# A change to a kernel

A Trainium2 kernel in Tile for eight cores. Each change is traced through the code before it is run; then its result is given, and at the end why.

## The reference

~~~python
import numpy as np
import jax
import jax.numpy as jnp
def _softmax(x, axis=-1):
    return jax.nn.softmax(x, axis=axis)
def _gelu(x):
    return jax.nn.gelu(x, approximate=True)
def _silu(x):
    return jax.nn.silu(x)
def _sigmoid(x):
    return jax.nn.sigmoid(x)
def _layernorm(x, axis=-1, eps=1e-05):
    m = jnp.mean(x, axis=axis, keepdims=True)
    v = jnp.var(x, axis=axis, keepdims=True)
    return (x - m) / jnp.sqrt(v + eps)
def _scatter_add(tgt, idx, src, axis=0):
    return tgt.at[idx].add(src)
def _segment_sum(src, seg, n):
    return jax.ops.segment_sum(src, seg, n)
kernel_name = 'mk_rec_standalone_d1_rec_r8_c379e7'
def setup_float32(seed: int=0):
    np.random.seed(seed)
    _w = jnp.asarray
    def _rec_inputs():
        import jax
        import jax.numpy as jnp
        _rk = jax.random.key(0)
        r_x = -0.000292821 + 1.00034 * jax.random.normal(jax.random.fold_in(_rk, 1), (512, 64, 32), jnp.float32)
        return r_x
    r_x = _rec_inputs()
    def _L0_rec_setup():
        import jax, jax.numpy as jnp
        import numpy as np
        B, F, E = (256, 64, 32)
        H1, H2 = (64, 64)
        def _cin_layer(x0, hidden, W, b, n_fields, h_prev):
            Wr = W.reshape(W.shape[0], n_fields, h_prev)
            z = jnp.einsum('ofh,bef,beh->boe', Wr, x0, hidden) + b[:, None]
            return jax.nn.relu(z)
        key = jax.random.key(0)
        k_x, k_w1, k_b1, k_w2, k_b2 = jax.random.split(key, 5)
        x = jax.random.normal(k_x, (B, F, E), dtype=jnp.float32)
        lim1 = float(np.sqrt(6.0 / (F * F + 2 * H1)))
        W1 = jax.random.uniform(k_w1, (2 * H1, F * F), jnp.float32, -lim1, lim1)
        b1 = jnp.zeros((2 * H1,), jnp.float32)
        lim2 = float(np.sqrt(6.0 / (F * H1 + H2)))
        W2 = jax.random.uniform(k_w2, (H2, F * H1), jnp.float32, -lim2, lim2)
        b2 = jnp.zeros((H2,), jnp.float32)
        return {'x': x, 'W1': W1, 'b1': b1, 'W2': W2, 'b2': b2}
    _L0_rec_all = _L0_rec_setup()
    _L0_rec_in = {k: v for k, v in _L0_rec_all.items() if k in ('W1', 'b1', 'W2', 'b2')}
    del _L0_rec_all
    return {'r_x': r_x, 'L0_rec_W1': _L0_rec_in['W1'], 'L0_rec_b1': _L0_rec_in['b1'], 'L0_rec_W2': _L0_rec_in['W2'], 'L0_rec_b2': _L0_rec_in['b2']}
def reference_float32(r_x, L0_rec_W1, L0_rec_b1, L0_rec_W2, L0_rec_b2):
    import jax
    import jax.numpy as jnp
    def _L0_rec_ref(x, W1, b1, W2, b2):
        import jax, jax.numpy as jnp
        import numpy as np
        B, F, E = (256, 64, 32)
        H1, H2 = (64, 64)
        def _cin_layer(x0, hidden, W, b, n_fields, h_prev):
            Wr = W.reshape(W.shape[0], n_fields, h_prev)
            z = jnp.einsum('ofh,bef,beh->boe', Wr, x0, hidden) + b[:, None]
            return jax.nn.relu(z)
        x0 = jnp.transpose(x, (0, 2, 1))
        z1 = _cin_layer(x0, x0, W1, b1, F, F)
        direct1, nxt = (z1[:, :H1, :], z1[:, H1:, :])
        hidden1 = jnp.transpose(nxt, (0, 2, 1))
        z2 = _cin_layer(x0, hidden1, W2, b2, F, H1)
        out = jnp.concatenate([direct1, z2], axis=1)
        return jnp.sum(out, axis=-1)
    y = _L0_rec_ref(r_x, L0_rec_W1, L0_rec_b1, L0_rec_W2, L0_rec_b2)
    return y
_drawn_inputs = setup_float32
def setup_float32(seed=0):
    import zlib
    import numpy as np
    out = dict(_drawn_inputs(seed))
    spreads = {'L0_rec_b1': (0.0, 0.1), 'L0_rec_b2': (0.0, 0.1)}
    factors = {}
    for name, (base, spread) in spreads.items():
        noise = np.random.default_rng([zlib.crc32(name.encode()), seed]).standard_normal(out[name].shape)
        drawn = base * np.exp(spread * noise) if base else spread * noise
        out[name] = jnp.asarray(drawn.astype(out[name].dtype))
    for name, factor in factors.items():
        out[name] = (out[name] * factor).astype(out[name].dtype)
    return out
def setup_inputs():
    return {k: jnp.asarray(v).astype(jnp.bfloat16) for k, v in setup_float32(0).items()}
def reference(**inputs):
    out = reference_float32(**{k: v.astype(jnp.float32) for k, v in inputs.items()})
    return jax.tree.map(lambda v: v.astype(jnp.bfloat16), out)
~~~

## The kernel

This version passes the check below.

~~~python
import numpy as np
import ml_dtypes
import concourse.bass as bass
from concourse import mybir
ALU = mybir.AluOpType
AF = mybir.ActivationFunctionType
BF = mybir.dt.bfloat16
F32 = mybir.dt.float32
X_AX = mybir.AxisListType.X
SQ_UV = []
P_UV = [(0, 1), (0, 2), (0, 3), (1, 2), (1, 3), (2, 3)]
SIZES = (16, 16, 16, 16)
NC_ = len(SIZES)
OFF = [sum(SIZES[:c]) for c in range(NC_)]
NP_ = 2 * len(P_UV)
NS = 2 * len(SQ_UV) + 5
L1, L2, L3, LD = NS - 5, NS - 3, NS - 2, NS - 1
NT = NP_ + NS
JMIN = min(v for _, v in P_UV)
NJ = 4 - JMIN
SQ_NAMES = [f"sq{u}{v}{k}" for u, v in SQ_UV for k in range(2)] + ["L1a", "L1b", "L2", "L34", "D"]
ORDER = """
    x0zm x0a w1:a i2 xs2 idn EH xs1 S_small EF x0b S_L1 ni Ex2 a0_D:p xs3 Ex6 Vx2:v Ey3 w2 pmisc Vx6:v Ex5 Vy3:a
    Ex1 Vx5:a pr0_23:v Ex4 Vx1:a Ey2 Vx4:v Ex0 Vy2:a gp_13:p gp_23:v Ey1 Ex7 Xa_2 Vx0:a gp_01:v gp_12:p Ex3
    gp_02:v Tp4 Vy1:a Y_2 gp_03:v g_L2:p Tp0 Wp4:a pr0_13:v Xb_2 Tp2 g_L3:p Wp0:a z1_0_p231 pr0_02:v Xb_3
    z1_0_p230 pr0_01:p Vx7:a z1_0_p130 z1_0_p131 Wp2:v x0_1 Vx3:a z1_0_p020 TL2 z1_0_p021 pr0_03:v x0_2 s0_2 s0_0
    WL2:v Xa_3 a0_L34 z1_0_p030 g_L1:v Y_3 z1_0_p011 a0_L1a pr0_12:v Tq0 z1_0_p010 a0_L1b Xa_1 z1_0_L34 z1_0_p121
    Wq0:a Y_1 z1_0_p120 a0_L2 z1_0_L1a x0_3 z1_0_L1b Td pr2_13:v pr2_03:p z1_0_p031 Wd z1_0_L2 Xb_1 pr2_02:v
    z1_0_D T2 z1_2_p130 r1_0 pr2_01:v z1_2_p020 z1_2_p131 W2:a pr2_23:v Eh0_2 bc2 Eh0_3 a2_D:v Vh0_2:a Eh0_0
    pr2_12:v Eh0_1 Vh0_3:a z1_2_p230 Vh0_0:v Vh0_1:a z1_2_p011 z1_2_p120 a1_D:v s2_2 Q0_2:p Q0_5:v z1_2_p231
    a2_L34 s2_0 a2_L2 z1_2_p031 Q0_7:v a2_L1a z1_2_D z1_2_p010 a2_L1b z1_2_L34 z1_2_L1a Q0_1:v z1_2_p021 z1_2_L1b
    z1_2_p030 z1_2_L2 z1_2_p121 pr3_23:v s1_2 r1_2 pr3_02:p Q0_3:v s1_0 z1_1_D a1_L34 hs_2 z1_3_p231 a1_L1b
    z1_3_p230 Q0_4:v z1_1_L34 a1_L2 z1_1_L1b a1_L1a pr1_02:p z1_1_L2 a3_D:v s3_0 pr1_13:v z1_1_L1a a3_L1b s3_2
    hl_2 pr1_12:v a3_L1a z1_1_p131 pr1_23:v a3_L2 z1_1_p130 pr1_03:p z1_1_p121 a3_L34 z1_1_p021 pr3_13:v
    z1_1_p231 z1_1_p230 pr3_01:v z1_1_p120 z1_1_p020 Q0_0:v z1_3_p021 z1_3_L1b pr3_03:p z1_3_D z1_1_p030
    z1_1_p031 pr1_01:v z1_3_p010 z1_3_L1a Q0_6:v z1_1_p011 z1_1_p010 z2_0_2 pr3_12:p r1_1 Q2_3:v z1_3_L2 hs_1
    z1_3_p131 z2_0_5 Q2_2:v z1_3_p020 Q2_7:p z1_3_p130 z1_3_p121 Q2_6:v z1_3_p031 z1_3_p120 hl_1 z1_3_p030
    z1_3_p011 Q2_5:v z1_3_L34 z2_0_7 r1_3 z2_0_3 Q2_4:v hs_3 z2_0_1 z2_0_6 Q2_0:v Q2_1:p z2_0_4 z2_2_6 Q1_6:v
    z2_0_0 hl_3 z2_2_2 r2_0 Q1_1:v z2_2_4 z2_2_3 z2_2_7 Q1_3:v z2_1_6 Q1_2:p z2_2_1 Q1_0:v z2_2_5 z2_1_3 Q1_4:v
    z2_1_0 z2_1_1 Q3_2:v z2_1_4 z2_2_0 Q3_4:v z2_3_2 r2_2 Q3_0:p z2_1_2 Q3_6:v z2_3_4 Q1_7:v s1 z2_3_6 Q3_3:v s1c
    z2_1_7 Q3_7:p Q1_5:v z2_3_0 z2_3_3 Q3_5:v z2_1_5 Q3_1:v r2_1 z2_3_5 red_1 z2_3_1 red_0 z2_3_7 red_2 r2_3
""".split()
def input_shard_spec():
    return {"r_x": (("core_a", "core_b", "hbm"), None, None)}
def _pairs():
    sq = [[(8 * a + u + 4 * k, 4 * b + v) for a in range(8) for b in range(16)] for u, v in SQ_UV for k in range(2)]
    l1 = [(4 * k + u, 32 + 4 * kk + u) for u in range(4) for k in range(8) for kk in range(8)]
    l2 = [(32 * g + 4 * k + u, 32 * g + 16 + 4 * kk + u)
          for g in range(2) for u in range(4) for k in range(4) for kk in range(4)]
    l3 = [(16 * g + 4 * k + u, 16 * g + 8 + 4 * kk + u)
          for k in range(2) for u in range(4) for g in range(4) for kk in range(2)]
    l4 = [(8 * g + u, 8 * g + u + 4) for u in range(4) for g in range(8)]
    return sq + [l1[:128], l1[128:], l2, l3 + l4]
def _tables():
    c = np.zeros((128, LD, 64), np.float32)
    for t, prs in enumerate(_pairs()):
        for p, (f, h) in enumerate(prs):
            c[p, t, f] = -1
            c[p, t, h] = -1
    e = np.zeros((128, 4, 16), np.float32)
    for p in range(128):
        for g in range(4):
            e[p, g, 4 * g + p // 32] = 1
    return np.concatenate([c.reshape(128, LD * 64), e.reshape(128, 64)], 1).astype(ml_dtypes.bfloat16)
def _ap(t, off, dims):
    base = t[:, 0:1]
    return bass.AP(base.tensor, base.offset + off, [list(base.ap[0])] + [list(d) for d in dims])
def kernel(tc, ins, outs):
    nc = tc.nc
    x, W1, b1, W2, b2 = (ins[k] for k in ("r_x", "L0_rec_W1", "L0_rec_b1", "L0_rec_W2", "L0_rec_b2"))
    out = outs[0]
    ni_tab = nc.inline_tensor(_tables(), name="ni_tab")
    W = [32 * n for n in SIZES]
    xs = {c: nc.dram_tensor(f"xs{c}", (64, W[c]), BF) for c in range(1, NC_)}
    hs = {c: nc.dram_tensor(f"hs{c}", (64, W[c]), BF) for c in range(1, NC_)}
    DV, PL, AC, PE, SP = nc.vector, nc.gpsimd, nc.scalar, nc.tensor, nc.sync
    ENG = {"a": AC, "v": DV, "p": PL, "s": SP}
    with (
        tc.sbuf_pool(name="one", bufs=1) as one,
        tc.sbuf_pool(name="p3", bufs=3) as p3,
        tc.sbuf_pool(name="qp", bufs=11) as qp,
        tc.psum_pool(name="pa", bufs=5) as pa,
        tc.psum_pool(name="pz", bufs=3) as pz,
        tc.manual_schedule(),
    ):
        x0 = one.tile([128, 2048], BF, name="x0")
        x0z = one.tile([128, W[0]], BF, name="x0z")
        w1 = one.tile([128, 4096], BF, name="w1")
        w2 = one.tile([64, 512], BF, name="w2")
        w2m = one.tile([128, 256], BF, name="w2m")
        X = [one.tile([128, 8, W[c]], BF, name=f"X{c}") for c in range(NC_)]
        Y = [one.tile([128, NJ, W[c]], BF, name=f"Y{c}") for c in range(NC_)]
        ni = one.tile([128, LD + 1, 64], BF, name="ni")
        bb = one.tile([128, 2], BF, name="bb")
        bias = one.tile([128, 2], F32, name="bias")
        idn = one.tile([128, 128], BF, name="idn")
        i2 = one.tile([128, 64], BF, name="i2")
        EF = one.tile([128, 8, 128], BF, name="EF")
        EH = one.tile([128, 4, 128], BF, name="EH")
        S = one.tile([128, LD, 128], BF, name="S")
        wg = one.tile([128, NT - 1, 128], BF, name="wg")
        w1t = one.tile([128, NT, 128], BF, name="w1t")
        w2t = one.tile([128, 8, 256], BF, name="w2t")
        R1 = one.tile([128, 2048], BF, name="R1")
        S2 = one.tile([128, 32], F32, name="S2")
        b2r = one.tile([1, 64], BF, name="b2r")
        ones = one.tile([1, 128], BF, name="ones")
        S2z = one.tile([128, 64], BF, name="S2z")
        mask = one.tile([128, 2], F32, name="mask")
        ROWS = (64, 64 - SIZES[-1], SIZES[-1])
        mine = [one.tile([n, 64], BF, name=f"mine{k}") for k, n in enumerate(ROWS)]
        every = [one.tile([n, 8, 64], BF, name=f"every{k}") for k, n in enumerate(ROWS)]
        S1 = one.tile([128, 64], BF, name="S1")
        ps, sq, pr, z1s, z2s, H, Q, R2, cnt = {}, {}, {}, {}, {}, {}, {}, {}, {}
        def bank():
            return pa.tile([128, 512], F32, name="pst", tag="pa")
        def cols(c):
            return slice(32 * OFF[c], 32 * OFF[c] + W[c])
        def evac(eng, dst, src, scale=1.0):
            if eng is AC:
                if scale == 1.0:
                    AC.copy(dst, src)
                else:
                    AC.mul(dst, src, scale)
            elif scale == 1.0:
                DV.tensor_copy(out=dst, in_=src)
            else:
                DV.tensor_scalar(out=dst, in0=src, scalar1=scale, scalar2=None, op0=ALU.mult)
        def xdma(eng, dst, c):
            eng.dma_start(out=dst.rearrange("f (b e) -> f b e", e=32),
                          in_=x[OFF[c]:OFF[c] + SIZES[c]].rearrange("b f e -> f b e"))
        def sel(dst, a, adims, b=None, bdims=None, eng=DV):
            if b is None:
                eng.tensor_copy(out=dst, in_=_ap(i2, a, adims))
            else:
                eng.tensor_tensor(out=dst, in0=_ap(i2, a, adims), in1=_ap(i2, b, bdims), op=ALU.add)
        def consts(n):
            if n == "i2":
                PL.memset(i2[:], 0.0)
                for base in (0, -64):
                    PL.affine_select(out=i2[:], in_=i2[:], compare_op=ALU.not_equal, fill=1.0, base=base,
                                     pattern=[[-1, 64]], channel_multiplier=1)
            elif n == "idn":
                PL.memset(idn[:], 0.0)
                PL.affine_select(out=idn[:], in_=idn[:], compare_op=ALU.not_equal, fill=1.0, base=0,
                                 pattern=[[-1, 128]], channel_multiplier=1)
            elif n == "S_small":
                for g in range(2):
                    sel(S[:, L2, 64 * g:64 * g + 64].rearrange("f (u a b) -> f u a b", u=4, a=4),
                        32 * g, [[1, 4], [4, 4], [0, 4]], 32 * g + 16, [[1, 4], [0, 4], [4, 4]], PL)
                for k in range(2):
                    sel(S[:, L3, 32 * k:32 * k + 32].rearrange("f (u g b) -> f u g b", u=4, g=4),
                        4 * k, [[1, 4], [16, 4], [0, 2]], 8, [[1, 4], [16, 4], [4, 2]], PL)
                sel(S[:, L3, 64:96].rearrange("f (u g) -> f u g", u=4), 0, [[1, 4], [8, 8]], 4, [[1, 4], [8, 8]], PL)
                PL.memset(S[:, L3, 96:128], 0.0)
            elif n == "x0zm":
                DV.memset(x0z[64:128, :], 0.0)
            elif n == "pmisc":
                PL.dma_start(out=bb[:, 0:1], in_=b1[:].unsqueeze(1))
                for hf in range(2):
                    PL.dma_start(out=bb[64 * hf:64 * hf + 64, 1:2], in_=b2[:].unsqueeze(1))
                PL.memset(wg[:, G + L3, 96:128], 0.0)
                PL.memset(w1t[64:128, G + LD, :], 0.0)
                PL.dma_start(out=b2r[:], in_=b2[:].unsqueeze(0))
                PL.memset(ones[:], 1.0)
                PL.memset(mask[:], 0.0)
                for hf in range(2):
                    PL.memset(mask[64 * hf:64 * hf + 64, hf:hf + 1], 1.0)
            elif n == "EH":
                sel(EH[:].rearrange("f j (a b) -> f j a b", a=8), 0, [[1, 4], [0, 8], [4, 16]])
            elif n == "EF":
                sel(EF[:].rearrange("f i (a b) -> f i a b", a=8), 0, [[1, 8], [8, 8], [0, 16]])
            elif n == "S_L1":
                sel(S[:, L1:L1 + 2, :].rearrange("f t (u a b) -> f (t u) a b", u=2, a=8),
                    0, [[1, 4], [4, 8], [0, 8]], 32, [[1, 4], [0, 8], [4, 8]])
            else:
                u, v = int(n[2]), int(n[3])
                k = SQ_UV.index((u, v))
                sel(S[:, 2 * k:2 * k + 2, :].rearrange("f t (a b) -> f t a b", a=8),
                    u, [[4, 2], [8, 8], [0, 16]], v, [[0, 2], [0, 8], [4, 16]])
        G = NP_
        def gather(n, eng):
            def add(dst, a, adims, b, bdims):
                eng.tensor_tensor(out=dst, in0=_ap(w1, a, adims), in1=_ap(w1, b, bdims), op=ALU.add)
            if n == "g_L1":
                add(wg[:, G + L1:G + L1 + 2, :].rearrange("o t (u a b) -> o (t u) a b", u=2, a=8),
                    32, [[65, 4], [256, 8], [4, 8]], 2048, [[65, 4], [4, 8], [256, 8]])
            elif n == "g_L2":
                for g in range(2):
                    add(wg[:, G + L2, 64 * g:64 * g + 64].rearrange("o (u a b) -> o u a b", u=4, a=4),
                        2080 * g + 16, [[65, 4], [256, 4], [4, 4]], 2080 * g + 1024, [[65, 4], [4, 4], [256, 4]])
            elif n == "g_L3":
                for k in range(2):
                    add(wg[:, G + L3, 32 * k:32 * k + 32].rearrange("o (u g b) -> o u g b", u=4, g=4),
                        256 * k + 8, [[65, 4], [1040, 4], [4, 2]], 512 + 4 * k, [[65, 4], [1040, 4], [256, 2]])
                add(wg[:, G + L3, 64:96].rearrange("o (u g) -> o u g", u=4),
                    4, [[65, 4], [520, 8]], 256, [[65, 4], [520, 8]])
            else:
                u, v = int(n[-2]), int(n[-1])
                k = G + 2 * SQ_UV.index((u, v)) if n.startswith("g_") else 2 * P_UV.index((u, v))
                add(wg[:, k:k + 2, :].rearrange("o t (a b) -> o t a b", a=8),
                    64 * u + v, [[256, 2], [512, 8], [4, 16]], 64 * v + u, [[4, 2], [8, 8], [256, 16]])
        def tgroup(n):
            if n == "L2":
                return G + L2, 2
            k = int(n[1:])
            if n[0] == "q":
                return G + 2 * k, min(4, L1 + 2 - 2 * k)
            return 2 * k, min(4, NP_ - 2 * k)
        def transp(n):
            ps[n] = bank()
            t0, m = tgroup(n)
            for k in range(m):
                PE.matmul(ps[n][:, 128 * k:128 * k + 128], lhsT=wg[:, t0 + k, :], rhs=idn[:], start=True, stop=True)
        def transp_evac(n, eng):
            t0, m = tgroup(n)
            evac(eng, w1t[:, t0:t0 + m, :], ps[n][:, 0:128 * m].rearrange("p (t o) -> p t o", t=m),
                 0.5 if t0 >= G else 1.0)
        def diag():
            ps["d"] = bank()
            d = ps["d"][0:64, 0:128]
            PE.matmul(d, lhsT=_ap(w1, 0, [[65, 64]]), rhs=idn[:], start=True, stop=False)
            for t in range(LD):
                PE.matmul(d, lhsT=ni[:, t, :], rhs=w1t[:, G + t, :], start=False, stop=(t == L3))
        def z1_tile(c, n):
            if c not in z1s:
                z1s[c] = zbank()
                cnt["z1", c] = 0
            if n[0] == "p":
                t = 2 * P_UV.index((int(n[1]), int(n[2]))) + int(n[3])
                rhs = pr[c][:, t, 0:W[c]]
            else:
                t = G + SQ_NAMES.index(n)
                rhs = sq[c][:, t - G, 0:W[c]]
            k = cnt["z1", c]
            PE.matmul(z1s[c][:, 0:W[c]], lhsT=w1t[:, t, :], rhs=rhs, start=(k == 0), stop=(k == NT - 1))
            cnt["z1", c] = k + 1
        def zbank():
            return pz.tile([128, 512], F32, name="z", tag="z")
        def z2_tile(c, i):
            if c not in z2s:
                z2s[c] = zbank()
                cnt["z2", c] = 0
                if c == NC_ - 1:
                    PE.matmul(z2s[c][:, 0:256], lhsT=ones[:], rhs=b2r[:].unsqueeze(1).broadcast_to([1, 4, 64]),
                              start=True, stop=False)
            k = cnt["z2", c]
            cnt["z2", c] = k + 1
            if c == NC_ - 1:
                for t in range(4):
                    for g in range(4):
                        PE.matmul(z2s[c][:, 64 * g:64 * g + 64], lhsT=Q[c, i][:, t, 128 * g:128 * g + 128],
                                  rhs=w2t[:, i, 64 * t:64 * t + 64], start=False, stop=(k == 7 and t == 3 and g == 3))
                return
            h = W[c] // 2
            for t in range(4):
                for hf in range(2):
                    PE.matmul(z2s[c][64 * hf:64 * hf + 64, 0:h], lhsT=w2t[:, i, 64 * t:64 * t + 64],
                              rhs=Q[c, i][:, t, h * hf:h * hf + h],
                              start=(k == 0 and t == 0), stop=(k == 7 and t == 3))
        def expand(n):
            ps[n] = bank()
            if n[0] == "h":
                c, t = int(n[1]), int(n[3])
                PE.matmul(ps[n][:, 0:W[c]], lhsT=EH[64:128, t, :], rhs=R1[64:128, cols(c)], start=True, stop=True)
            else:
                lhs = EH if n[0] == "y" else EF
                PE.matmul(ps[n][:, 0:W[0]], lhsT=lhs[:, int(n[1]), :], rhs=x0z[:], start=True, stop=True)
        def expand_evac(n, eng):
            if n[0] == "h":
                c, t = int(n[1]), int(n[3])
                if c not in H:
                    H[c] = p3.tile([128, 4, 512], BF, name="H")
                evac(eng, H[c][:, t, 0:W[c]], ps[n][:, 0:W[c]])
            elif n[0] == "y":
                evac(eng, Y[0][:, int(n[1]) - JMIN, :], ps[n][:, 0:W[0]])
            else:
                evac(eng, X[0][:, int(n[1]), :], ps[n][:, 0:W[0]])
        def s1red():
            ps["s1"] = bank()
            rv = R1[:].rearrange("o (b e) -> o b e", e=32)
            for e in range(32):
                PE.matmul(ps["s1"][:, 0:64], lhsT=idn[:], rhs=rv[:, :, e], start=(e == 0), stop=(e == 31))
        def s1fin():
            AC.copy(S1[:], ps["s1"][:, 0:64])
            p = bank()
            PE.matmul(p[0:64, 0:64], lhsT=S1[:], rhs=idn[:, 0:64], start=True, stop=True)
            AC.copy(mine[0][:], p[0:64, 0:64])
        bias_done = []
        def step(word):
            n, _, e = word.partition(":")
            eng = ENG.get(e)
            if n in ("i2", "idn", "S_small", "pmisc", "EH", "EF", "x0zm") or n.startswith("S_"):
                consts(n)
            elif n in ("x0a", "x0b"):
                hf = int(n == "x0b")
                xdma(SP, x0[64:128, cols(0)] if hf else x0z[0:64, :], 0)
            elif n == "w1":
                eng.dma_start(out=w1[:], in_=W1[:, :])
            elif n == "ni":
                SP.dma_start(out=ni[:].rearrange("p t f -> p (t f)"), in_=ni_tab[:, :])
            elif n.startswith("xs"):
                xdma(SP, xs[int(n[2:])][:, :], int(n[2:]))
            elif n.startswith("x0_"):
                c = int(n[3:])
                SP.dma_start(out=x0[:, cols(c)], in_=xs[c][:, :].unsqueeze(0).broadcast_to([2, 64, W[c]]))
            elif n.startswith("Y_"):
                c = int(n[2:])
                SP.dma_start(out=Y[c][:].rearrange("p j n -> p (j n)"),
                             in_=xs[c].rearrange("(h j) n -> h (j n)", j=4)[:, W[c] * JMIN:]
                             .unsqueeze(0).broadcast_to([8, 16, W[c] * NJ]))
            elif n.startswith(("Xa_", "Xb_")):
                c, k = int(n[3:]), 4 * int(n[1] == "b")
                SP.dma_start(out=X[c][:, k:k + 4, :].rearrange("p i n -> p (i n)"),
                             in_=xs[c].rearrange("(f i) n -> f (i n)", i=8)[:, W[c] * k:W[c] * (k + 4)]
                             .unsqueeze(1).broadcast_to([8, 16, 4 * W[c]]))
            elif n == "w2":
                SP.dma_start(out=w2[:].rearrange("o (f h) -> o f h", f=8),
                             in_=W2.rearrange("o (f i h) -> o f i h", i=8, h=64)[:, :, bass.ds(SP.partition_id(), 1), :]
                             .rearrange("o f i h -> o f (i h)"))
            elif n.startswith(("Ex", "Ey", "Eh")):
                expand(n[1:])
            elif n.startswith(("Vx", "Vy", "Vh")):
                expand_evac(n[1:], eng)
            elif n.startswith("g"):
                gather(n, eng)
            elif n == "Td":
                diag()
            elif n == "Wd":
                AC.copy(w1t[0:64, G + LD, :], ps["d"][0:64, 0:128])
            elif n == "T2":
                ps[n] = bank()
                for k in range(4):
                    PE.matmul(ps[n][:, 64 * k:64 * k + 64], lhsT=_ap(w2, k, [[4, 128]]), rhs=i2[0:64, :],
                              start=True, stop=True)
            elif n == "W2":
                evac(eng, w2m[:], ps["T2"][:, 0:256])
            elif n == "bc2":
                cc.remote_dma_broadcast_einops(w2t[:], w2m[:], remote_sem=cc.sems[3], repeat="R p f -> S p R f")
                cc.wait_inc(cc.sems[3], 16, acquire=[w2t[:]])
            elif n.startswith("T"):
                transp(n[1:])
            elif n.startswith("W"):
                transp_evac(n[1:], eng)
            elif n.startswith("z1_"):
                z1_tile(int(n[3]), n[5:])
            elif n.startswith("z2_"):
                z2_tile(int(n[3]), int(n[5]))
            elif n.startswith("pr"):
                c, u, v = int(n[2]), int(n[4]), int(n[5])
                if c not in pr:
                    pr[c] = p3.tile([128, NP_, 512], BF, name="pr")
                k = 2 * P_UV.index((u, v))
                eng.tensor_tensor(out=pr[c][:, k:k + 2, 0:W[c]], in0=X[c][:, u:u + 5:4, :],
                                  in1=Y[c][:, v - JMIN:v - JMIN + 1, :].broadcast_to([128, 2, W[c]]), op=ALU.mult)
            elif n.startswith("Q"):
                c, i = int(n[1]), int(n[3])
                Q[c, i] = qp.tile([128, 4, 512], BF, name="Q")
                eng.tensor_tensor(out=Q[c, i][:, :, 0:W[c]],
                                  in0=X[c][:, i, :].unsqueeze(1).broadcast_to([128, 4, W[c]]),
                                  in1=H[c][:, :, 0:W[c]], op=ALU.mult)
            elif n.startswith("r1_"):
                c = int(n[3:])
                if not bias_done:
                    bias_done.append(AC.copy(bias[:], bb[:]))
                AC.activation(out=R1[:, cols(c)], in_=z1s[c][:, 0:W[c]], func=AF.Relu, bias=bias[:, 0:1])
            elif n.startswith("hs_"):
                c = int(n[3:])
                SP.dma_start(out=hs[c][:, :], in_=R1[64:128, cols(c)])
            elif n.startswith("hl_"):
                c = int(n[3:])
                H[c] = p3.tile([128, 4, 512], BF, name="H")
                SP.dma_start(out=H[c][:, :, 0:W[c]],
                             in_=hs[c].rearrange("(h t) n -> h t n", t=4).unsqueeze(0).broadcast_to([8, 16, 4, W[c]]))
            elif n.startswith("r2_"):
                c = int(n[3:])
                R2[c] = p3.tile([128, 256], BF, name="R2")
                if c == NC_ - 1:
                    AC.activation(out=R2[c][:], in_=z2s[c][:, 0:256], func=AF.Relu)
                    return
                AC.activation(out=R2[c][:, 0:W[c] // 2], in_=z2s[c][:, 0:W[c] // 2], func=AF.Relu, bias=bias[:, 1:2])
            elif n.startswith("red_"):
                c = int(n[4:])
                h = SIZES[c] // 2
                DV.tensor_reduce(out=S2[:, OFF[c] // 2:OFF[c] // 2 + h],
                                 in_=R2[c][:, 0:W[c] // 2].rearrange("o (b e) -> o b e", e=32), op=ALU.add, axis=X_AX)
                DV.tensor_tensor(out=S2z[:, OFF[c]:OFF[c] + 2 * h].rearrange("o (h b) -> o h b", h=2),
                                 in0=S2[:, OFF[c] // 2:OFF[c] // 2 + h].unsqueeze(1).broadcast_to([128, 2, h]),
                                 in1=mask[:].unsqueeze(2).broadcast_to([128, 2, h]), op=ALU.mult)
            elif n == "s1":
                s1red()
            elif n == "s1c":
                s1fin()
            elif n[0] == "s" and n[1].isdigit():
                c, k = int(n[1]), int(n[3:])
                for t in range(k, min(k + 2, LD)):
                    hf = t % 2
                    ps["a", c, SQ_NAMES[t]] = p = bank()
                    PE.matmul(p[:, 0:W[c]], lhsT=S[64 * hf:64 * hf + 64, t, :],
                              rhs=x0z[0:64, :] if c == 0 and hf == 0 else x0[64 * hf:64 * hf + 64, cols(c)],
                              start=True, stop=True)
            elif n[0] == "a" and n[1].isdigit():
                c, m = int(n[1]), n[3:]
                if c not in sq:
                    sq[c] = p3.tile([128, NS, 512], BF, name="sq")
                dst = sq[c][:, SQ_NAMES.index(m), 0:W[c]]
                if m == "D":
                    src = x0z[:] if c == 0 else x0[:, cols(c)]
                    if eng is AC:
                        AC.activation(out=dst, in_=src, func=AF.Square)
                    else:
                        eng.tensor_tensor(out=dst, in0=src, in1=src, op=ALU.mult)
                    return
                AC.activation(out=dst, in_=ps["a", c, m][:, 0:W[c]], func=AF.Square)
            else:
                raise ValueError(word)
        with tc.collective(replica_groups=[list(range(8))], shared_outs=[w2t[:]] + [e[:] for e in every], sems=4) as cc:
            for word in ORDER:
                step(word)
            for k in range(3):
                if k:
                    n = ROWS[k]
                    pf = bank()
                    if k == 1:
                        PE.matmul(pf[0:n, 0:64], lhsT=S2z[:, 0:n], rhs=i2[:], start=True, stop=True)
                    else:
                        for g in range(4):
                            PE.matmul(pf[0:n, 0:64], lhsT=ni[:, LD, 16 * g:16 * g + 16],
                                      rhs=R2[NC_ - 1][:, 64 * g:64 * g + 64], start=(g == 0), stop=(g == 3))
                    AC.copy(mine[k][:], pf[0:n, 0:64])
                cc.remote_dma_broadcast_einops(every[k][:], mine[k][:], remote_sem=cc.sems[k], repeat="R p f -> S p R f")
            for k in range(3):
                cc.wait_inc(cc.sems[k], 16, acquire=[every[k][:]])
        ov = out.rearrange("(r p) f -> p r f", r=8)
        SP.dma_start(out=ov[:, :, 0:64], in_=every[0][:])
        SP.dma_start(out=ov[0:ROWS[1], :, 64:128], in_=every[1][:])
        SP.dma_start(out=ov[ROWS[1]:64, :, 64:128], in_=every[2][:])
~~~

## The check

Each version is built for the chip and then run in the instruction-level simulator with its race detector on. The run must end, and the outputs must be finite and agree with the reference within bounds. A version can fail by a data race, a semaphore race, a deadlock, NaN or inf, wrong values, a read of memory that it has not written, or a refusal by the build. The simulator fills memory that was never written with NaN and refuses most reads of bytes that still belong to an earlier tile. Tile gives a tile its slot at its first write; tiles of one tag take their slots in the order in which the code first writes them, while other ready work may be reordered; a deadlock over slots is found when the kernel is built.

## Change 1, to the kernel above

~~~diff
--- before.py
+++ after.py
@@ -20,25 +20,26 @@
 NJ = 4 - JMIN
 SQ_NAMES = [f"sq{u}{v}{k}" for u, v in SQ_UV for k in range(2)] + ["L1a", "L1b", "L2", "L34", "D"]
 ORDER = """
-    x0zm x0a w1:a i2 xs2 idn EH xs1 S_small EF x0b S_L1 ni Ex2 a0_D:p xs3 Ex6 Vx2:v Ey3 w2 pmisc Vx6:v Ex5 Vy3:a
-    Ex1 Vx5:a pr0_23:v Ex4 Vx1:a Ey2 Vx4:v Ex0 Vy2:a gp_13:p gp_23:v Ey1 Ex7 Xa_2 Vx0:a gp_01:v gp_12:p Ex3
-    gp_02:v Tp4 Vy1:a Y_2 gp_03:v g_L2:p Tp0 Wp4:a pr0_13:v Xb_2 Tp2 g_L3:p Wp0:a z1_0_p231 pr0_02:v Xb_3
-    z1_0_p230 pr0_01:p Vx7:a z1_0_p130 z1_0_p131 Wp2:v x0_1 Vx3:a z1_0_p020 TL2 z1_0_p021 pr0_03:v x0_2 s0_2 s0_0
-    WL2:v Xa_3 a0_L34 z1_0_p030 g_L1:v Y_3 z1_0_p011 a0_L1a pr0_12:v Tq0 z1_0_p010 a0_L1b Xa_1 z1_0_L34 z1_0_p121
-    Wq0:a Y_1 z1_0_p120 a0_L2 z1_0_L1a x0_3 z1_0_L1b Td pr2_13:v pr2_03:p z1_0_p031 Wd z1_0_L2 Xb_1 pr2_02:v
-    z1_0_D T2 z1_2_p130 r1_0 pr2_01:v z1_2_p020 z1_2_p131 W2:a pr2_23:v Eh0_2 bc2 Eh0_3 a2_D:v Vh0_2:a Eh0_0
-    pr2_12:v Eh0_1 Vh0_3:a z1_2_p230 Vh0_0:v Vh0_1:a z1_2_p011 z1_2_p120 a1_D:v s2_2 Q0_2:p Q0_5:v z1_2_p231
-    a2_L34 s2_0 a2_L2 z1_2_p031 Q0_7:v a2_L1a z1_2_D z1_2_p010 a2_L1b z1_2_L34 z1_2_L1a Q0_1:v z1_2_p021 z1_2_L1b
-    z1_2_p030 z1_2_L2 z1_2_p121 pr3_23:v s1_2 r1_2 pr3_02:p Q0_3:v s1_0 z1_1_D a1_L34 hs_2 z1_3_p231 a1_L1b
-    z1_3_p230 Q0_4:v z1_1_L34 a1_L2 z1_1_L1b a1_L1a pr1_02:p z1_1_L2 a3_D:v s3_0 pr1_13:v z1_1_L1a a3_L1b s3_2
-    hl_2 pr1_12:v a3_L1a z1_1_p131 pr1_23:v a3_L2 z1_1_p130 pr1_03:p z1_1_p121 a3_L34 z1_1_p021 pr3_13:v
-    z1_1_p231 z1_1_p230 pr3_01:v z1_1_p120 z1_1_p020 Q0_0:v z1_3_p021 z1_3_L1b pr3_03:p z1_3_D z1_1_p030
-    z1_1_p031 pr1_01:v z1_3_p010 z1_3_L1a Q0_6:v z1_1_p011 z1_1_p010 z2_0_2 pr3_12:p r1_1 Q2_3:v z1_3_L2 hs_1
-    z1_3_p131 z2_0_5 Q2_2:v z1_3_p020 Q2_7:p z1_3_p130 z1_3_p121 Q2_6:v z1_3_p031 z1_3_p120 hl_1 z1_3_p030
-    z1_3_p011 Q2_5:v z1_3_L34 z2_0_7 r1_3 z2_0_3 Q2_4:v hs_3 z2_0_1 z2_0_6 Q2_0:v Q2_1:p z2_0_4 z2_2_6 Q1_6:v
-    z2_0_0 hl_3 z2_2_2 r2_0 Q1_1:v z2_2_4 z2_2_3 z2_2_7 Q1_3:v z2_1_6 Q1_2:p z2_2_1 Q1_0:v z2_2_5 z2_1_3 Q1_4:v
-    z2_1_0 z2_1_1 Q3_2:v z2_1_4 z2_2_0 Q3_4:v z2_3_2 r2_2 Q3_0:p z2_1_2 Q3_6:v z2_3_4 Q1_7:v s1 z2_3_6 Q3_3:v s1c
-    z2_1_7 Q3_7:p Q1_5:v z2_3_0 z2_3_3 Q3_5:v z2_1_5 Q3_1:v r2_1 z2_3_5 red_1 z2_3_1 red_0 z2_3_7 red_2 r2_3
+    x0zm x0a w1:a i2 xs2 idn EH x0b pmisc EF xs3 S_L1 xs1 Ey2 a0_D:v ni Ex0 Vy2:a S_small Ex4 w2 Vx0:a Ex1 Vx4:v
+    Ex5 Vx1:a Ex6 pr0_02:v Vx5:a Ey1 Vx6:a Ey3 pr0_12:v gp_02:p Vy1:a Ex7 gp_01:v Ex2 Xb_2 gp_13:p Vx7:a Ex3
+    Vy3:v Tp0 Xa_2 Vx2:a gp_23:p pr0_01:v s0_2 Wp0:a Y_2 gp_03:p Tp4 pr0_13:v Vx3:a Y_3 z1_0_p011 g_L2:p
+    z1_0_p010 Wp4:a pr0_23:v T2 Xa_3 z1_0_p021 pr0_03:p a0_L2 z1_0_p020 g_L1:v z1_0_p231 Xb_3 W2:a gp_12:v
+    z1_0_p130 a0_L34 z1_0_p230 Y_1 Tp2 z1_0_p131 x0_2 Wp2:a s0_0 bc2 Tq0 g_L3:p Xa_1 z1_0_p030 a0_L1b Wq0:v
+    z1_0_p121 Xb_1 a0_L1a TL2 z1_0_L1b WL2:v z1_0_p120 x0_1 z1_0_L1a z1_0_L34 pr2_01:v pr2_13:p z1_0_L2 Td x0_3
+    pr2_12:v z1_2_p010 Wd z1_0_p031 pr2_02:v z1_2_p120 z1_0_D pr2_23:v z1_2_p021 pr2_03:p r1_0 z1_2_p020
+    z1_2_p131 z1_2_p231 Eh0_3 Eh0_0 Vh0_3:v Eh0_1 Vh0_0:a Eh0_2 z1_2_p011 Vh0_1:a pr3_12:v pr3_01:p z1_2_p031
+    Vh0_2:a z1_2_p121 pr3_13:v z1_2_p230 z1_3_p121 Q0_1:v z1_2_p030 z1_3_p131 a2_D:a s2_2 Q0_0:p s2_0 Q0_7:v
+    a2_L34 z1_2_D z1_2_p130 a2_L1a z1_2_L34 a2_L1b zb_0 Q0_5:v z1_2_L1a z1_3_p011 a2_L2 z1_2_L1b z2_0_1 Q0_4:v
+    z1_2_L2 z2_0_7 r1_2 z2_0_5 pr3_03:v hs_2 z2_0_4 pr3_02:p pr1_02:v a1_D:a s1_0 pr1_01:v s1_2 a3_D:a z1_1_p020
+    pr1_23:v a1_L1b z1_1_p010 z1_1_p021 a1_L1a Q0_6:v pr1_13:p z1_1_L1b hl_2 z1_1_p231 a1_L2 z1_1_D a1_L34
+    z1_1_L1a pr1_12:v z1_1_L2 z2_0_0 pr1_03:v z1_1_p120 pr3_23:p z1_1_p121 Q0_2:v z1_1_p131 z1_1_p130 z1_1_p031
+    z1_1_p030 Q0_3:v z1_1_L34 z1_1_p011 z1_1_p230 Q2_2:p z1_3_p230 r1_1 z1_3_p231 Q2_3:v z2_0_2 hs_1 z1_3_p030
+    z1_3_p021 Q2_6:v z1_3_p020 z1_3_p120 s3_0 s3_2 Q2_0:v a3_L1a z1_3_D z1_3_p010 a3_L2 hl_1 z1_3_L1a Q2_1:v
+    a3_L34 z1_3_p130 Q2_4:p z1_3_L2 a3_L1b z1_3_p031 z1_3_L34 z1_3_L1b Q2_7:v z2_0_6 r1_3 z2_0_3 Q2_5:v hs_3 zb_2
+    z2_2_0 r2_0:a z2_2_6 Q1_3:v z2_2_5 z2_2_2 Q1_2:p Q1_6:v hl_3 z2_2_3 z2_2_4 Q1_7:v z2_2_1 s1 Q1_4:v z2_2_7
+    s1c:a s1m e_0 Q1_5:v r2_2:a zb_1 z2_1_4 s1k:a Q1_1:p m_0:a zb_3 z2_1_2 Q3_2:v z2_1_3 e_2 z2_1_5 Q3_5:v m_2:a
+    z2_3_2 z2_1_6 Q3_0:v z2_3_5 z2_1_7 Q1_0:v bz_0 bz_4 bz_2 Q3_3:p z2_1_1 z2_3_0 o_0 Q3_6:v z2_1_0 o_4 r2_1:a
+    o_2 Q3_4:v z2_3_6 e_1 m_1:a Q3_7:v z2_3_4 bz_1 z2_3_3 Q3_1:v z2_3_7 o_1 z2_3_1 r2_3:a e_3 m_3:a bz_3 o_3
 """.split()
 def input_shard_spec():
     return {"r_x": (("core_a", "core_b", "hbm"), None, None)}
@@ -91,8 +92,8 @@
         X = [one.tile([128, 8, W[c]], BF, name=f"X{c}") for c in range(NC_)]
         Y = [one.tile([128, NJ, W[c]], BF, name=f"Y{c}") for c in range(NC_)]
         ni = one.tile([128, LD + 1, 64], BF, name="ni")
-        bb = one.tile([128, 2], BF, name="bb")
-        bias = one.tile([128, 2], F32, name="bias")
+        bb = one.tile([128, 1], BF, name="bb")
+        bias = one.tile([128, 1], F32, name="bias")
         idn = one.tile([128, 128], BF, name="idn")
         i2 = one.tile([128, 64], BF, name="i2")
         EF = one.tile([128, 8, 128], BF, name="EF")
@@ -102,12 +103,9 @@
         w1t = one.tile([128, NT, 128], BF, name="w1t")
         w2t = one.tile([128, 8, 256], BF, name="w2t")
         R1 = one.tile([128, 2048], BF, name="R1")
-        S2 = one.tile([128, 32], F32, name="S2")
         b2r = one.tile([1, 64], BF, name="b2r")
         ones = one.tile([1, 128], BF, name="ones")
-        S2z = one.tile([128, 64], BF, name="S2z")
-        mask = one.tile([128, 2], F32, name="mask")
-        ROWS = (64, 64 - SIZES[-1], SIZES[-1])
+        ROWS = SIZES + (64,)
         mine = [one.tile([n, 64], BF, name=f"mine{k}") for k, n in enumerate(ROWS)]
         every = [one.tile([n, 8, 64], BF, name=f"every{k}") for k, n in enumerate(ROWS)]
         S1 = one.tile([128, 64], BF, name="S1")
@@ -157,15 +155,10 @@
                 DV.memset(x0z[64:128, :], 0.0)
             elif n == "pmisc":
                 PL.dma_start(out=bb[:, 0:1], in_=b1[:].unsqueeze(1))
-                for hf in range(2):
-                    PL.dma_start(out=bb[64 * hf:64 * hf + 64, 1:2], in_=b2[:].unsqueeze(1))
                 PL.memset(wg[:, G + L3, 96:128], 0.0)
                 PL.memset(w1t[64:128, G + LD, :], 0.0)
                 PL.dma_start(out=b2r[:], in_=b2[:].unsqueeze(0))
                 PL.memset(ones[:], 1.0)
-                PL.memset(mask[:], 0.0)
-                for hf in range(2):
-                    PL.memset(mask[64 * hf:64 * hf + 64, hf:hf + 1], 1.0)
             elif n == "EH":
                 sel(EH[:].rearrange("f j (a b) -> f j a b", a=8), 0, [[1, 4], [0, 8], [4, 16]])
             elif n == "EF":
@@ -222,6 +215,8 @@
             PE.matmul(d, lhsT=_ap(w1, 0, [[65, 64]]), rhs=idn[:], start=True, stop=False)
             for t in range(LD):
                 PE.matmul(d, lhsT=ni[:, t, :], rhs=w1t[:, G + t, :], start=False, stop=(t == L3))
+        def zbank():
+            return pz.tile([128, 512], F32, name="z", tag="z")
         def z1_tile(c, n):
             if c not in z1s:
                 z1s[c] = zbank()
@@ -237,27 +232,19 @@
             cnt["z1", c] = k + 1
         def zbank():
             return pz.tile([128, 512], F32, name="z", tag="z")
+        def z2_bias(c):
+            z2s[c] = zbank()
+            n = W[c] // 128
+            PE.matmul(z2s[c][:, 0:64 * n], lhsT=ones[:], rhs=b2r[:].unsqueeze(1).broadcast_to([1, n, 64]),
+                      start=True, stop=False)
+            cnt["z2", c] = 0
         def z2_tile(c, i):
-            if c not in z2s:
-                z2s[c] = zbank()
-                cnt["z2", c] = 0
-                if c == NC_ - 1:
-                    PE.matmul(z2s[c][:, 0:256], lhsT=ones[:], rhs=b2r[:].unsqueeze(1).broadcast_to([1, 4, 64]),
-                              start=True, stop=False)
-            k = cnt["z2", c]
-            cnt["z2", c] = k + 1
-            if c == NC_ - 1:
-                for t in range(4):
-                    for g in range(4):
-                        PE.matmul(z2s[c][:, 64 * g:64 * g + 64], lhsT=Q[c, i][:, t, 128 * g:128 * g + 128],
-                                  rhs=w2t[:, i, 64 * t:64 * t + 64], start=False, stop=(k == 7 and t == 3 and g == 3))
-                return
-            h = W[c] // 2
+            cnt["z2", c] += 1
             for t in range(4):
-                for hf in range(2):
-                    PE.matmul(z2s[c][64 * hf:64 * hf + 64, 0:h], lhsT=w2t[:, i, 64 * t:64 * t + 64],
-                              rhs=Q[c, i][:, t, h * hf:h * hf + h],
-                              start=(k == 0 and t == 0), stop=(k == 7 and t == 3))
+                for g in range(W[c] // 128):
+                    PE.matmul(z2s[c][:, 64 * g:64 * g + 64], lhsT=Q[c, i][:, t, 128 * g:128 * g + 128],
+                              rhs=w2t[:, i, 64 * t:64 * t + 64], start=False,
+                              stop=(cnt["z2", c] == 8 and t == 3 and g == W[c] // 128 - 1))
         def expand(n):
             ps[n] = bank()
             if n[0] == "h":
@@ -281,11 +268,6 @@
             rv = R1[:].rearrange("o (b e) -> o b e", e=32)
             for e in range(32):
                 PE.matmul(ps["s1"][:, 0:64], lhsT=idn[:], rhs=rv[:, :, e], start=(e == 0), stop=(e == 31))
-        def s1fin():
-            AC.copy(S1[:], ps["s1"][:, 0:64])
-            p = bank()
-            PE.matmul(p[0:64, 0:64], lhsT=S1[:], rhs=idn[:, 0:64], start=True, stop=True)
-            AC.copy(mine[0][:], p[0:64, 0:64])
         bias_done = []
         def step(word):
             n, _, e = word.partition(":")
@@ -336,8 +318,8 @@
             elif n == "W2":
                 evac(eng, w2m[:], ps["T2"][:, 0:256])
             elif n == "bc2":
-                cc.remote_dma_broadcast_einops(w2t[:], w2m[:], remote_sem=cc.sems[3], repeat="R p f -> S p R f")
-                cc.wait_inc(cc.sems[3], 16, acquire=[w2t[:]])
+                cc.remote_dma_broadcast_einops(w2t[:], w2m[:], remote_sem=cc.sems[NC_ + 1], repeat="R p f -> S p R f")
+                cc.wait_inc(cc.sems[NC_ + 1], 16, acquire=[w2t[:]])
             elif n.startswith("T"):
                 transp(n[1:])
             elif n.startswith("W"):
@@ -363,7 +345,7 @@
                 c = int(n[3:])
                 if not bias_done:
                     bias_done.append(AC.copy(bias[:], bb[:]))
-                AC.activation(out=R1[:, cols(c)], in_=z1s[c][:, 0:W[c]], func=AF.Relu, bias=bias[:, 0:1])
+                AC.activation(out=R1[:, cols(c)], in_=z1s[c][:, 0:W[c]], func=AF.Relu, bias=bias[:])
             elif n.startswith("hs_"):
                 c = int(n[3:])
                 SP.dma_start(out=hs[c][:, :], in_=R1[64:128, cols(c)])
@@ -375,22 +357,42 @@
             elif n.startswith("r2_"):
                 c = int(n[3:])
                 R2[c] = p3.tile([128, 256], BF, name="R2")
-                if c == NC_ - 1:
-                    AC.activation(out=R2[c][:], in_=z2s[c][:, 0:256], func=AF.Relu)
-                    return
-                AC.activation(out=R2[c][:, 0:W[c] // 2], in_=z2s[c][:, 0:W[c] // 2], func=AF.Relu, bias=bias[:, 1:2])
-            elif n.startswith("red_"):
-                c = int(n[4:])
-                h = SIZES[c] // 2
-                DV.tensor_reduce(out=S2[:, OFF[c] // 2:OFF[c] // 2 + h],
-                                 in_=R2[c][:, 0:W[c] // 2].rearrange("o (b e) -> o b e", e=32), op=ALU.add, axis=X_AX)
-                DV.tensor_tensor(out=S2z[:, OFF[c]:OFF[c] + 2 * h].rearrange("o (h b) -> o h b", h=2),
-                                 in0=S2[:, OFF[c] // 2:OFF[c] // 2 + h].unsqueeze(1).broadcast_to([128, 2, h]),
-                                 in1=mask[:].unsqueeze(2).broadcast_to([128, 2, h]), op=ALU.mult)
+                h = W[c] // 2
+                if eng is AC:
+                    AC.activation(out=R2[c][:, 0:h], in_=z2s[c][:, 0:h], func=AF.Relu)
+                else:
+                    DV.tensor_scalar(out=R2[c][:, 0:h], in0=z2s[c][:, 0:h], scalar1=0.0, scalar2=None, op0=ALU.max)
+            elif n.startswith("zb_"):
+                z2_bias(int(n[3:]))
+            elif n.startswith("e_"):
+                c = int(n[2:])
+                ps[n] = bank()
+                m = W[c] // 128
+                for g in range(m):
+                    PE.matmul(ps[n][0:SIZES[c], 0:64], lhsT=ni[:, LD, 16 * g:16 * g + SIZES[c]],
+                              rhs=R2[c][:, 64 * g:64 * g + 64], start=(g == 0), stop=(g == m - 1))
+            elif n.startswith("m_"):
+                c = int(n[2:])
+                evac(eng, mine[c][:], ps[f"e_{c}"][0:SIZES[c], 0:64])
+            elif n.startswith("bz_"):
+                k = int(n[3:])
+                cc.remote_dma_broadcast_einops(every[k][:], mine[k][:], remote_sem=cc.sems[k], repeat="R p f -> S p R f")
+                cc.wait_inc(cc.sems[k], 16, acquire=[every[k][:]])
+            elif n.startswith("o_"):
+                k = int(n[2:])
+                if k == NC_:
+                    SP.dma_start(out=ov[:, :, 0:64], in_=every[k][:])
+                else:
+                    SP.dma_start(out=ov[OFF[k]:OFF[k] + SIZES[k], :, 64:128], in_=every[k][:])
             elif n == "s1":
                 s1red()
             elif n == "s1c":
-                s1fin()
+                evac(eng, S1[:], ps["s1"][:, 0:64])
+            elif n == "s1m":
+                ps[n] = bank()
+                PE.matmul(ps[n][0:64, 0:64], lhsT=S1[:], rhs=idn[:, 0:64], start=True, stop=True)
+            elif n == "s1k":
+                evac(eng, mine[NC_][:], ps["s1m"][0:64, 0:64])
             elif n[0] == "s" and n[1].isdigit():
                 c, k = int(n[1]), int(n[3:])
                 for t in range(k, min(k + 2, LD)):
@@ -414,24 +416,8 @@
                 AC.activation(out=dst, in_=ps["a", c, m][:, 0:W[c]], func=AF.Square)
             else:
                 raise ValueError(word)
-        with tc.collective(replica_groups=[list(range(8))], shared_outs=[w2t[:]] + [e[:] for e in every], sems=4) as cc:
+        ov = out.rearrange("(r p) f -> p r f", r=8)
+        with tc.collective(replica_groups=[list(range(8))], shared_outs=[w2t[:]] + [e[:] for e in every],
+                           sems=NC_ + 2) as cc:
             for word in ORDER:
                 step(word)
-            for k in range(3):
-                if k:
-                    n = ROWS[k]
-                    pf = bank()
-                    if k == 1:
-                        PE.matmul(pf[0:n, 0:64], lhsT=S2z[:, 0:n], rhs=i2[:], start=True, stop=True)
-                    else:
-                        for g in range(4):
-                            PE.matmul(pf[0:n, 0:64], lhsT=ni[:, LD, 16 * g:16 * g + 16],
-                                      rhs=R2[NC_ - 1][:, 64 * g:64 * g + 64], start=(g == 0), stop=(g == 3))
-                    AC.copy(mine[k][:], pf[0:n, 0:64])
-                cc.remote_dma_broadcast_einops(every[k][:], mine[k][:], remote_sem=cc.sems[k], repeat="R p f -> S p R f")
-            for k in range(3):
-                cc.wait_inc(cc.sems[k], 16, acquire=[every[k][:]])
-        ov = out.rearrange("(r p) f -> p r f", r=8)
-        SP.dma_start(out=ov[:, :, 0:64], in_=every[0][:])
-        SP.dma_start(out=ov[0:ROWS[1], :, 64:128], in_=every[1][:])
-        SP.dma_start(out=ov[ROWS[1]:64, :, 64:128], in_=every[2][:])
~~~

### Trace

1. The diff, hunk by hunk.
 - ORDER is rewritten. It adds words `zb_`, `e_`, `m_`, `bz_`, `o_`, `s1m`, `s1k`, and moves work between engines. It touches tags pa (5), z (3), pr/sq/H/R2 (3 each) and Q (11).
 - `bb` and `bias` shrink to [128,1]. `S2`, `S2z` and `mask` go. `ROWS` becomes (16,16,16,16,64), so there are five `mine` and five `every` tiles.
 - `pmisc` loses the b2 column loads and the mask memsets.
 - `zbank` is defined twice. `z2_bias` is new, and `z2_tile` has only the transposed form.
 - `s1fin` is split into `s1c`, `s1m`, `s1k`. The w2 broadcast moves to `cc.sems[NC_ + 1]`.
 - `r2_` has no bias. `red_` goes; `e_`, `m_`, `bz_`, `o_` replace it and the tail loop. `ov` moves ahead of the collective, with `sems=NC_ + 2`.

2. Word dispatch. Does a new word fall into an older branch? `zb_0` is neither `z1_` nor `z2_`. `e_0` is not `Ex`, `Ey` or `Eh`. `bz_0` is not `bc2`. `s1m` and `s1k` are tested by equality before `n[0] == "s" and n[1].isdigit()`. `W2` is tested before `startswith("W")`. `ov` is bound before any `step` call. The second `zbank` is identical to the first, so every word dispatches as intended.

3. z slots, three. First writes run z1_0, z1_2 (`z1_2_p010`), z1_3 (`z1_3_p121`), `zb_0`, z1_1 (`z1_1_p020`), `zb_2`, `zb_1`, `zb_3`. The fourth needs a release: `r1_0`, the reader of z1_0, stands before `zb_0`. The fifth has `r1_2` before it. The sixth has `r1_1`, the seventh `r1_3`, and the eighth `r2_0`. Each release is earlier in ORDER than the allocation that needs it, and a wait that only points backward in ORDER cannot form a cycle.

4. Trip counts, since start and stop hang on them. z1_0: p011 p010 p021 p020 p231 p130 p230 p131 p030 L1b p121 p120 L1a L34 L2 p031 D is 17 = NT (12+5). z1_2, z1_3 and z1_1 also count 17 each, without repeats. z2_0 goes 1,7,5,4,0,2,6,3; z2_2 0,6,5,2,3,4,1,7; z2_1 4,2,3,5,6,7,1,0; z2_3 2,5,0,6,4,3,7,1. Each has eight, so `cnt == 8` is met, and `r2_0`, `r2_2`, `r2_1`, `r2_3` each follow the last of theirs.

5. Q slots, eleven. The sequence is Q0_1 Q0_0 Q0_7 Q0_5 Q0_4 Q0_6 Q0_2 Q0_3 Q2_2 Q2_3 Q2_6, then Q2_0 as the 12th, which reuses Q0_1; `z2_0_1` precedes it. Middle: Q1_7 is the 20th and needs nine slots released; z2_0's eight words and `z2_2_0` precede it. Q3_2, 24th, needs thirteen; all sixteen z2_0 and z2_2 words precede. Q3_3, 28th, needs seventeen; those sixteen and `z2_1_4` precede. Last: Q3_1, 32nd, needs 21, and all 24 z2_0, z2_2 and z2_1 words precede. The ones between hold by the same comparison.

6. The three-slot tags. pr opens 0,2,3,1; `pr1_02` comes after all z1_0 words. sq opens 0,2,1,3; `a3_D` also follows z1_0's last word. H opens 0,2,1,3; `hl_3` stands after all eight Q0 words. R2 opens 0,2,1,3; `r2_3` follows `e_0`, the only reader of R2[0].

7. pa banks, five. The expansions hold at most three at a time. At `s0_2` the live ones are x3 and two squares, plus Tp0: four; `Wp0` releases one before `Tp4`. `T2` is five allocations after `Ex3`, and `Vx3` precedes it. `s2_2 s2_0`, `s1_0 s1_2` and `s3_0 s3_2` each open four with no other live. In the tail `s1c` reads before `s1m`, and each `e_` is followed by its `m_`. No allocation waits on a later reader.

8. Producers before readers in the new order. Could a weight be read before its evacuation? `Tp0` follows gp_01 and gp_02; `Tp4` follows gp_13 and gp_23; `Tp2` follows gp_03 and gp_12; `Tq0` follows g_L1; `TL2` follows g_L2, g_L3 and the `pmisc` memset. `Wp0` precedes z1_0_p011, `Wp4` z1_0_p231, `Wp2` z1_0_p030, `Wq0` z1_0_L1b, and `WL2` z1_0_L34. `Td` follows all of these, as its LD=4 loop needs, and `Wd` precedes z1_0_D. `pr0_02` has Vx0, Vx4, Vy2; `pr0_23` has Vx2, Vx6, Vy3. Chunk loads x0_, Xa_, Xb_, Y_ precede their products. `bc2` has w2, T2 and W2 ahead of it and comes before z2_0_1.

9. Is the b2 path complete without bias column 1? `z2_bias` writes n = 512//128 = 4 copies of b2r through `ones` with `start=True` over columns 0:256 of all 128 partitions. Both tiles come from `pmisc`. By the Trainium skill's page on PSUM, `first_mm` clears the bank's bits and sets the written columns, so the later `start=False` matmuls add. No later start lands in that bank while it accumulates. The bias rides along o, as it should.

10. Values. `z2_tile` puts (b,e) on partitions: lhsT is Q columns 128g..128g+127, four batches of 32. `e_` uses `ni[:, LD, 16*g:16*g+16]`, where e[p,g,4g+p//32]=1, so trip g=0 fills rows 0..3 and g=3 rows 12..15; the other rows add zero. The result is [16,64], the shape of `mine[c]`, and `ni` index 4 exists (LD+1=5 entries). R2 is 256 wide and h = 256. `s1m` gives [64 batches, 64] from S1, for `mine[4]`. These match the reference sum over the last axis.

11. Operand rules. No PSUM reader carries `:p`; `Wq0:v` and `WL2:v` are VectorE reads of PSUM into SBUF bf16. The skill's PSUM page bars GpSimd from PSUM, and its `pr`, `Q`, `gp` words are SBUF only. `a0_D:v` reads one SBUF tensor twice, from the same start quadrant.

12. Semaphores. Indices 0..4 go to `bz_`, 5 to `bc2`, and six are declared. Each is incremented by one broadcast kind and waited for 16 once. Could the early waits lock the cores? Every core issues `bz_k` before its own wait k, in one order, and each `mine[k]` depends only on earlier words. The builder lines of `wait_inc` are left out; the `acquire=[every[k][:]]` form precedes each `o_k`.

13. Outputs and space. `o_0..o_3` write rows 16c..16c+15 by [16,8,64], `o_4` columns 0:64; disjoint and complete. SBUF comes to about 199,000 bytes per partition against about 208 KiB, over 13 KiB clear.

14. Weighing. No fault was found. The riskiest new access is `o_k` reading `every[k]` while other broadcasts are still in flight; it is closed by the per-chunk semaphore and `acquire=[every[k][:]]`. What remains is unseen collective behaviour. The forecast is a pass.

Verdict before the run: it passes the check (chance of passing: 88 in 100).

### Result

The version passed the check.

## Why change 1 passed

A near version gave wrong values:

~~~text
AssertionError: relative error 1.000000e+00 > 2e-2
assert 1.0 < 0.02
~~~

From that version to this one:

~~~diff
--- before.py
+++ after.py
@@ -21,12 +21,24 @@
 SQ_NAMES = [f"sq{u}{v}{k}" for u, v in SQ_UV for k in range(2)] + ["L1a", "L1b", "L2", "L34", "D"]
 ORDER = """
-    x0zm w1:s i2 x0a idn EF xs1 S_small EH ni S_L1 x0b pmisc w2 xs2 xs3 zb_0 zb_1 zb_2 g_L1:v g_L3:v Ex6 a0_D:a
-    g_L2:v Tq0 Ex2 Xb_1 gp_23:v Vx6:a Ey3 TL2 gp_13:v Wq0:a Xa_1 gp_12:v Ex5 WL2:a Ex1 gp_03:v Vx2:a Y_1 gp_02:v
-    Vy3:a gp_01:v Tp4 x0_1 Vx5:a Ey2 pr0_23:p Xb_2 Ex4 Vx1:a Ex0 Xa_2 Wp4:a Tp2 pr0_13:v Vy2:a Y_2 Tp0 Vx4:a x0_2
-    Ey1 pr0_12:v Vx0:a Td Xb_3 Wp2:a pr0_03:v T2 Xa_3 Wp0:a Ex7 pr0_02:v Vy1:a Y_3 Ex3 Wd pr0_01:v W2:a pr1_23:p
-    s0_2 Vx7:a pr1_13:v x0_3 a0_L34 s0_0 pr1_12:v a0_L2 a0_L1b pr1_03:v bc2 a0_L1a pr1_02:v a1_D:a pr1_01:v Vx3:a
-    s1_2 s1_0 a1_L34 a1_L2 pr2_13:v pr2_23:p a1_L1b pr2_12:v s2_2 a1_L1a pr2_03:v a2_D:a s2_0 pr2_02:v a2_L34
-    pr2_01:v a2_L2 a2_L1b a2_L1a pr3_13:v pr3_23:p s3_2 a3_D:a pr3_12:v s3_0 a3_L34 pr3_03:v a3_L2 pr3_02:v
-    a3_L1b a3_L1a pr3_01:v
+    x0zm x0a w1:a i2 xs2 idn EH x0b pmisc EF xs3 S_L1 xs1 Ey2 a0_D:v ni Ex0 Vy2:a S_small Ex4 w2 Vx0:a Ex1 Vx4:v
+    Ex5 Vx1:a Ex6 pr0_02:v Vx5:a Ey1 Vx6:a Ey3 pr0_12:v gp_02:p Vy1:a Ex7 gp_01:v Ex2 Xb_2 gp_13:p Vx7:a Ex3
+    Vy3:v Tp0 Xa_2 Vx2:a gp_23:p pr0_01:v s0_2 Wp0:a Y_2 gp_03:p Tp4 pr0_13:v Vx3:a Y_3 z1_0_p011 g_L2:p
+    z1_0_p010 Wp4:a pr0_23:v T2 Xa_3 z1_0_p021 pr0_03:p a0_L2 z1_0_p020 g_L1:v z1_0_p231 Xb_3 W2:a gp_12:v
+    z1_0_p130 a0_L34 z1_0_p230 Y_1 Tp2 z1_0_p131 x0_2 Wp2:a s0_0 bc2 Tq0 g_L3:p Xa_1 z1_0_p030 a0_L1b Wq0:v
+    z1_0_p121 Xb_1 a0_L1a TL2 z1_0_L1b WL2:v z1_0_p120 x0_1 z1_0_L1a z1_0_L34 pr2_01:v pr2_13:p z1_0_L2 Td x0_3
+    pr2_12:v z1_2_p010 Wd z1_0_p031 pr2_02:v z1_2_p120 z1_0_D pr2_23:v z1_2_p021 pr2_03:p r1_0 z1_2_p020
+    z1_2_p131 z1_2_p231 Eh0_3 Eh0_0 Vh0_3:v Eh0_1 Vh0_0:a Eh0_2 z1_2_p011 Vh0_1:a pr3_12:v pr3_01:p z1_2_p031
+    Vh0_2:a z1_2_p121 pr3_13:v z1_2_p230 z1_3_p121 Q0_1:v z1_2_p030 z1_3_p131 a2_D:a s2_2 Q0_0:p s2_0 Q0_7:v
+    a2_L34 z1_2_D z1_2_p130 a2_L1a z1_2_L34 a2_L1b zb_0 Q0_5:v z1_2_L1a z1_3_p011 a2_L2 z1_2_L1b z2_0_1 Q0_4:v
+    z1_2_L2 z2_0_7 r1_2 z2_0_5 pr3_03:v hs_2 z2_0_4 pr3_02:p pr1_02:v a1_D:a s1_0 pr1_01:v s1_2 a3_D:a z1_1_p020
+    pr1_23:v a1_L1b z1_1_p010 z1_1_p021 a1_L1a Q0_6:v pr1_13:p z1_1_L1b hl_2 z1_1_p231 a1_L2 z1_1_D a1_L34
+    z1_1_L1a pr1_12:v z1_1_L2 z2_0_0 pr1_03:v z1_1_p120 pr3_23:p z1_1_p121 Q0_2:v z1_1_p131 z1_1_p130 z1_1_p031
+    z1_1_p030 Q0_3:v z1_1_L34 z1_1_p011 z1_1_p230 Q2_2:p z1_3_p230 r1_1 z1_3_p231 Q2_3:v z2_0_2 hs_1 z1_3_p030
+    z1_3_p021 Q2_6:v z1_3_p020 z1_3_p120 s3_0 s3_2 Q2_0:v a3_L1a z1_3_D z1_3_p010 a3_L2 hl_1 z1_3_L1a Q2_1:v
+    a3_L34 z1_3_p130 Q2_4:p z1_3_L2 a3_L1b z1_3_p031 z1_3_L34 z1_3_L1b Q2_7:v z2_0_6 r1_3 z2_0_3 Q2_5:v hs_3 zb_2
+    z2_2_0 r2_0:a z2_2_6 Q1_3:v z2_2_5 z2_2_2 Q1_2:p Q1_6:v hl_3 z2_2_3 z2_2_4 Q1_7:v z2_2_1 s1 Q1_4:v z2_2_7
+    s1c:a s1m e_0 Q1_5:v r2_2:a zb_1 z2_1_4 s1k:a Q1_1:p m_0:a zb_3 z2_1_2 Q3_2:v z2_1_3 e_2 z2_1_5 Q3_5:v m_2:a
+    z2_3_2 z2_1_6 Q3_0:v z2_3_5 z2_1_7 Q1_0:v bz_0 bz_4 bz_2 Q3_3:p z2_1_1 z2_3_0 o_0 Q3_6:v z2_1_0 o_4 r2_1:a
+    o_2 Q3_4:v z2_3_6 e_1 m_1:a Q3_7:v z2_3_4 bz_1 z2_3_3 Q3_1:v z2_3_7 o_1 z2_3_1 r2_3:a e_3 m_3:a bz_3 o_3
 """.split()
 def input_shard_spec():
~~~

The place most easily broken is the schedule itself. `step` emits only what `ORDER` names, and the tail that used to send and store the results is gone, so `ov` is written only by `o_0` to `o_4`. The passing `ORDER` has all five, each after its `bz_`. That word follows the right evacuation: `s1k:a` before `bz_4`, `m_0:a` before `bz_0`, and likewise for 1, 2 and 3.

The near version's list ends at `pr3_01:v`. It has expansions, gathers, squares and products, and `zb_0 zb_1 zb_2`, but no `z1_`, `r1_`, `Q`, `z2_`, `r2_`, `e_`, `m_`, `bz_` or `o_` word. So nothing writes the output. The message's relative error of exactly 1.0 fits an output left at zero; that is likely, as the message names no tensor. The rules say unwritten memory is filled with NaN, yet the run reported a finite error, so the output buffer seems to be an exception; the message does not say.

The deciding rule comes from the code: every output row must have an `o_` word, preceded by a complete chain. Here rows `OFF[k]` to `OFF[k] + SIZES[k]` cover 64 rows of columns 64:128, and `o_4` covers columns 0:64. Each group also gets its full count: 17 for each `z1_`, 8 for each `z2_`, so each `stop` is reached.

The trace in hindsight. Steps 4 and 13 decided it: complete counts, and outputs "disjoint and complete". No step's conclusion proves false, but step 4 lists `L1b` before `p121` for z1_0, where `ORDER` has `z1_0_p121` first; the count of 17 is not affected. Recounted: the four `z1_` groups have 17 words each, the four `z2_` groups 8 each, the `Q` chain 32 with each reuse after its reader, and SBUF comes to about 199,100 bytes, about 13,700 under the limit. Step 12 rested on left-out builder lines for the collective. The pass settles in the simulator that its counts and the `acquire=[every[k][:]]` waits hold; nothing about a chip run follows.

To carry over. When a kernel's work list is rewritten and the fixed tail that stored the results is folded into it, check that every output region has its storing word and that each accumulation group reaches the count its `stop` tests.
